# A change to a kernel

A Trainium2 kernel in raw Bass. Each change is traced through the code before it is run; then its result is given, and at the end why.

## The inputs

The reference program's inputs, by name, type and shape:

~~~text
L0_attn_hidden_states: float32 [1, 4096, 256]
L0_attn_Wq: float32 [256, 256]
L0_attn_bq: float32 [256]
L0_attn_Wk: float32 [256, 256]
L0_attn_bk: float32 [256]
L0_attn_Wv: float32 [256, 256]
L0_attn_bv: float32 [256]
L0_attn_Wo: float32 [256, 256]
L0_attn_bo: float32 [256]
L0_attn_rel_W: float32 [3, 512]
L0_attn_rel_b: float32 [3]
L0_attn_logical_bias: float32 [16, 3]
L0_attn_gate_W: float32 [16, 256]
L0_attn_gate_b: float32 [16]
L0_ffn_Wg: float32 [256, 8]
L0_ffn_W1: float32 [8, 256, 1024]
L0_ffn_b1: float32 [8, 1024]
L0_ffn_W2: float32 [8, 1024, 256]
L0_ffn_b2: float32 [8, 256]
~~~

## The kernel

This version passes the check below. Parts that the changes do not touch are left out, as marked.

~~~python
from contextlib import ExitStack
import concourse.bass as bass
from concourse import mybir
F32 = mybir.dt.float32
F16 = mybir.dt.float16
U32 = mybir.dt.uint32
I32 = mybir.dt.int32
ALU = mybir.AluOpType
ACT = mybir.ActivationFunctionType
AX = mybir.AxisListType
P = 128
S, D, H, HD = 4096, 256, 16, 16
NT = S // P
KC = D // P
PAIRS = H // 2
HH = H // 2
NB, BI = 8, 16
IS = P // 2
JU = 512
UNITS = S // JU
SPU = 2 * JU // P
STEPS = 2 * NT
VW = HD + 1
VPAD = H * VW + 15
E, F, TOP = 8, 1024, 2
FT = F // P
TB = 512
BT = TB // P
NBLK = (TOP * S - E) // TB + E
PAD = NT // 2
GT = 4
GROUPS = NT // GT
EPS = 1e-5
EXP_MAX = 43.0
M_ROW = 6 * BI
ROWS = M_ROW + BI
MXU = S // 512
PAIRN = PAIRS * MXU
MX_RING = 3
AHEAD = 16
START = 2 * (PAIRN + AHEAD)
OUT_AT = 1
M_UNIT = 6
R_AHEAD, D_AHEAD = 4, 3
CLAMP_SLOT, ACC_SLOT = 1, 0
UNROLL, LOOPS = 10, 3
C_MAPS = (12, 13)
def step_ring(jt, slot):
    return START + 4 * jt + 2 * slot + (1 if jt > OUT_AT else 0)
def step_bank(jt, slot):
    return step_ring(jt, slot) % MX_RING
OUT_RING = START + 4 * OUT_AT + 4
OUT_BANK = OUT_RING % MX_RING
def in_chunks(eng, chunk):
    with eng.Fori(0, LOOPS) as turn:
        for n in range(UNROLL):
            chunk(turn * UNROLL + n, n % 2, turn * (UNROLL // 2) + n // 2 + 1, False)
    for c in range(LOOPS * UNROLL, NT):
        chunk(c, c % 2, c // 2 + 1, c == NT - 1)
def by_block(tokens):
    return tokens.rearrange("o (t i b) d -> (o b) i t d", i=BI, b=NB)
def bank_owner(jobs, n, ring=8):
    if n < ring:
        return None
    eng = jobs[n - ring]
    return eng, sum(1 for e in jobs[:n - ring + 1] if e == eng)
def identity_into(nc, pool, t, zeroed, made):
    nc.gpsimd.memset(t, 0.0).then_inc(zeroed, 1)
    pool.wait_ge(zeroed, 1)
    nc.gpsimd.affine_select(out=t, in_=t, compare_op=ALU.not_equal, fill=1.0, base=0,
                            pattern=[[-1, P]], channel_multiplier=1).then_inc(made, 1)
def project_inputs(nc, kst, vp, hidden, wqT, bq, wkT, bk, wvT, bv, relT, rel_b, lbT, gwT, gate_b,
                   q_dram, c_dram, const_dram, dj_dram):
    with ExitStack() as ctx:
        def sb(name, shape, dt=F32):
            return ctx.enter_context(nc.sbuf_tensor("a_" + name, shape, dt))
        def sem(name):
            return ctx.enter_context(nc.semaphore("a_" + name))
        ps = ctx.enter_context(nc.psum_tensor("a_ps", [P, 8, 512], F32))
# ... lines 80 to 123 left out
        at = {job: n for n, job in enumerate(kinds)}
        qk_order = [j for k, j in kinds if k == "QK"]
        freed = {"act": act_job, "dve": dve_job}
        N_W = 14
        block = ctx.enter_context(nc.Block())
        def act_before(n):
            return sum(1 for e in jobs[:n] if e == "act")
        def dve_before(n):
            return sum(1 for e in jobs[:n] if e == "dve")
        def parts_of(m):
            return {2: own_room, 3: rooms[:, 0], 0: rooms[:, 1], 1: own_room}[m]
        @block.sync
        def _(sp):
# ... lines 137 to 157 left out
            for part, t in ((0, chi), (1, chi), (2, clo)):
                for k in range(2):
                    for b in range(NB):
                        sp.dma_start(c_dram[:, part, k].rearrange("x (i b) h -> b i x h", b=NB)[b],
                                     t[BI * b:BI * b + BI, k]).then_inc(stored, 16)
            for j in range(8):
                sp.wait_ge(act_job, act_before(at["DJ", j]) + 1)
# ... lines 165 to 167 left out
            for m in (2, 3):
                sp.wait_ge(k_filled[m], 16 * 32)
            sp.wait_ge(stored, 16 * (32 + 1 + 6 * NB))
        @block.gpsimd
        def _(pool):
            identity_into(nc, pool, ident[:, :], zeroed, ident_made)
            nc.gpsimd.memset(vp[:, :, 0:H * VW].rearrange("p t (h w) -> p t h w", w=VW)[:, :, :, HD:VW], 1.0).then_inc(ones_made, 1)
            nc.gpsimd.memset(vp[:, :, H * VW:VPAD], 0.0).then_inc(ones_made, 1)
        @block.vector
        def _(dve):
            chain = [0]
            def link(ins):
                chain[0] += 1
                ins.then_inc(dve_step, 1)
                dve.wait_ge(dve_step, chain[0])
            def normalise(q):
                dve.wait_ge(std_done, q + 1)
                link(nc.vector.reciprocal(rstd[:, 8 * q:8 * q + 8], std[:, 8 * q:8 * q + 8]))
                for t in range(8 * q, 8 * q + 8):
                    nc.vector.tensor_scalar(x[:, t], x[:, t], mv[:, t, 0:1], rstd[:, t:t + 1], ALU.subtract,
                                            ALU.mult).then_inc(xn_done, 1)
# ... lines 189 to 203 left out
            def coefficients():
# ... lines 205 to 208 left out
                nc.vector.tensor_tensor(consts[:, :, 4:4 + H], gate[:, :, :],
                                        mb[:, :].unsqueeze(1).broadcast_to([P, NT, H]), ALU.mult).then_inc(consts_done, 1)
                for k in range(2):
                    link(nc.vector.tensor_tensor(g[:, :, 0:H], gate[:, :, :],
                                                 lbd[:, k].unsqueeze(1).broadcast_to([P, NT, H]), ALU.mult))
                    link(nc.vector.tensor_copy(chi[:, k], g[:, :, 0:H]))
                    nc.vector.tensor_tensor(clo[:, k], g[:, :, 0:H], chi[:, k], ALU.subtract).then_inc(c_done, 1)
                    dve.wait_ge(c_done, k + 1)
            def job(n):
# ... lines 218 to 221 left out
                if kind == "QK":
                    m, tb = j // 8, j % 8
                    cols = slice(tb * 512, tb * 512 + 512)
                    dve.wait_ge(hi_done, qk_order.index(j) + 1)
                    if j == 8:
# ... lines 227 to 234 left out
                if kind == "V":
                    if j == 0:
                        dve.wait_ge(ones_made, 2)
                    dst = vp[:, 2 * j:2 * j + 2, 0:H * VW].rearrange("p t (h w) -> p t h w", w=VW)
                    for t in range(2):
                        ins = nc.vector.tensor_tensor(dst[:, t, :, 0:HD],
                                                      bank[:, t * D:t * D + D].rearrange("p (h w) -> p h w", w=HD),
                                                      bvb[:, :].rearrange("p (h w) -> p h w", w=HD), ALU.add)
                    ins.then_inc(dve_job, 1)
                if kind == "G":
                    w = NT // 2 * (H + 4)
                    nc.vector.tensor_tensor(g[:, j * 16:j * 16 + 16, :],
                                            bank[:, 0:w].rearrange("p (t n) -> p t n", n=H + 4),
                                            gb[:, :].unsqueeze(1).broadcast_to([P, 16, H + 4]), ALU.add).then_inc(dve_job, 1)
            done = 0
            for q in range(6):
                if q < 4:
                    dve.wait_ge(x_in[q], 16 * NB)
                    for t in range(8):
                        nc.vector.bn_stats(stats[:, t], x[:, 8 * q + t]).then_inc(dve_step, 1)
# ... lines 255 to 276 left out
        def _(act):
            for dst, src in ((wq[:, 1], wkT.rearrange("(c p) n -> p c n", p=P)),
# ... lines 279 to 290 left out
                             (bvb[:, :], bv.partition_broadcast(P))):
                act.dma_start(dst, src, allow_slow_non_contiguous=True).then_inc(w_in, 16)
            def deviations(q):
                act.wait_ge(var_done, q + 1)
                nc.scalar.activation(std[:, 8 * q:8 * q + 8], rstd[:, 8 * q:8 * q + 8], ACT.Sqrt).then_inc(std_done, 1)
# ... lines 296 to 336 left out
        def _(pe):
            pe.wait_ge(ident_made, 1)
            for n, (kind, j) in enumerate(kinds):
# ... lines 340 to 342 left out
                if kind == "T":
                    c, tb = j % 2, j // 2
                    pe.wait_ge(xn_done, 4 * tb + 4)
                    for t in range(4):
                        ins = pe.transpose(ps[:, n % 8, t * P:t * P + P], x[:, 4 * tb + t, c * P:c * P + P], ident[:, :])
                if kind == "QK":
                    m, tb = j // 8, j % 8
# ... lines 350 to 356 left out
                    for c in range(KC):
                        ins = pe.matmul(ps[:, n % 8, :], wq[:, m // 2, c, (m % 2) * P:(m % 2) * P + P],
                                        xnT[:, c, tb * 512:tb * 512 + 512], start=(c == 0), stop=(c == KC - 1))
                if kind == "G":
                    if j == 0:
                        pe.wait_ge(wts_done, 10)
                    for t in range(16):
                        tile = 16 * j + t
                        for c in range(KC):
                            ins = pe.matmul(ps[:, n % 8, t * (H + 4):(t + 1) * (H + 4)], xnT[:, c, tile * P:tile * P + P],
                                            gw[:, c, :], start=(c == 0), stop=(c == KC - 1))
                if kind == "DJ":
                    for c in range(KC):
                        ins = pe.matmul(ps[0:3, n % 8, :], wdj[:, c, :], xnT[:, c, j * 512:j * 512 + 512],
                                        start=(c == 0), stop=(c == KC - 1))
                if kind == "V":
                    for t in range(2):
                        tile = 2 * j + t
                        for c in range(KC):
                            ins = pe.matmul(ps[:, n % 8, t * D:t * D + D], xnT[:, c, tile * P:tile * P + P],
                                            wv[:, c, :], start=(c == 0), stop=(c == KC - 1))
                ins.then_inc(pe_job, 1)
def attend(nc, kst, vp, dj_dram, q_dram, c_dram, const_dram, m_dram, att_dram):
    with ExitStack() as ctx:
        def sb(name, shape, dt=F32):
            return ctx.enter_context(nc.sbuf_tensor("b_" + name, shape, dt))
        def sem(name):
            return ctx.enter_context(nc.semaphore("b_" + name))
        sc = ctx.enter_context(nc.psum_tensor("b_sc", [P, 2, 2, 512], F32))
        mx = ctx.enter_context(nc.psum_tensor("b_mx", [P, MX_RING, 512], F32))
        acc = ctx.enter_context(nc.psum_tensor("b_acc", [P, 4, P], F32))
        dj = sb("dj", [P, 2, 3, JU])
        rst = sb("rst", [ROWS, 2, NB, JU], F16)
        pr = sb("pr", [P, 2, 2, HH * P])
        qm = sb("qm", [P, 2, 2, PAIRS, P], F16)
        qx = sb("qx", [P, 2, PAIRS, P], F16)
        cm = sb("cm", [ROWS, 2, 2, NB, HH, BI], F16)
        cval = sb("cval", [ROWS, 2, NB, H], F16)
        eye = sb("eye", [ROWS, BI], F16)
        ident = sb("ident", [P, P])
        const = sb("const", [P, 2, H + 4])
# ... lines 398 to 407 left out
        names = ("zeroed", "ident_made", "eye_made", "q_zeroed", "ones_made", "att_zeroed",
                 "q_in", "qx_in0", "qx_in1", "m_out", "m_in", "dj_in0", "dj_in1", "const_in0", "const_in1", "cval_in0", "cval_in1", "c_made",
                 "scores_ready", "p_ready", "pv_done", "mx_ready", "mx_used", "m_step", "m_neg",
                 "d_ready", "e_ready", "sum_ready", "ln_ready", "r_ready", "hi_ready", "lo_ready",
                 "r_in0", "r_in1",
# ... lines 413 to 415 left out
        def waited(sp):
            sp.sem_inc(s["sp_waited"], 1)
        def parts_twice(x, ab, part):
            return q_dram[bass.ds(x, 1), ab, part].rearrange("o r q t -> o r (q t)").broadcast_to([2, BI, PAIRS * P])
        def sp_q(sp, x, par):
            for ab in range(2):
                for part in range(2):
                    row = 64 * ab + 32 * part
                    sp.dma_start(qm[row:row + 32, par, ab].rearrange("r q t -> r (q t)"),
                                 parts_twice(x, ab, part)).then_inc(s["q_in"], 16)
        def sp_qx(sp, x, par):
            for ab in range(2):
                for part in range(2):
                    row = 64 * ab + 32 * part
                    sp.dma_start(qx[row:row + 32, par].rearrange("r q t -> r (q t)"),
                                 parts_twice(x, ab, part)).then_inc(s[f"qx_in{par}"], 16)
        def sp_dj(sp, u):
            sp.dma_start(dj[:, u % 2], dj_dram[:, u * JU:u * JU + JU].partition_broadcast(P)).then_inc(s[f"dj_in{u % 2}"], 16)
        def sp_consts(sp, x, par):
            sp.dma_start(cval[0:M_ROW, par].rearrange("r b h -> r (b h)"),
                         c_dram[bass.ds(x, 1)].rearrange("o a k (i b) h -> (o a k i) (b h)", b=NB)).then_inc(s[f"cval_in{par}"], 16)
            sp.dma_start(const[:, par, 0:4],
                         const_dram[bass.ds(x, 1)].rearrange("o (b i) n -> (o i) b n", b=NB)[:, :, 0:4]).then_inc(s[f"const_in{par}"], 16)
            sp.dma_start(const[:, par, 4:4 + H],
                         const_dram[bass.ds(x, 1)].rearrange("o p n -> (o p) n")[:, 4:4 + H]).then_inc(s[f"const_in{par}"], 16)
        def sp_r(sp, x, u, k):
            sp.wait_ge(s["lo_ready"], 16 * x + 2 * u + k + 1)
            waited(sp)
            for part, t in enumerate((rhi, rlo, rhi)):
                row = 32 * part + BI * k
                sp.dma_start(rst[row:row + BI, u % 2], t[:, 2 * (u % 2) + k, :]).then_inc(s[f"r_in{u % 2}"], 16)
        def sp_att(sp, c):
            sp.wait_ge(s["att_made"], c + 1)
            waited(sp)
            sp.dma_start(att_dram[bass.ds(c, 1)].rearrange("o p n -> (o p) n"),
                         att[:, :, :].rearrange("p h w -> p (h w)")).then_inc(s["att_out"], 16)
        def sp_m_out(sp, x):
            sp.wait_ge(s["m_neg"], x + 1)
            waited(sp)
            sp.dma_start(m_dram[:, :], m16[:, :]).then_inc(s["m_out"], 16)
        def sp_m_in(sp, x, par):
            sp.wait_ge(s["m_out"], 16 * x + 16)
            waited(sp)
            sp.dma_start(cval[M_ROW:M_ROW + BI, par], m_dram.rearrange("(b i) h -> i b h", i=BI)).then_inc(s["m_in"], 16)
        @block.sync
        def _(sp):
# ... lines 462 to 470 left out
            sp.dma_start(att_dram[0], att[:, :, :].rearrange("p h w -> p (h w)")).then_inc(s["att_out"], 16)
            for u in range(2, 4):
                sp.wait_ge(s["d_ready"], 4 * (u - 1))
                sp_dj(sp, u)
            for k in range(2):
                sp_r(sp, 0, 0, k)
            sp_m_out(sp, 0)
            sp_m_in(sp, 0, 0)
            def chunk(c, par, nth, last):
                more = not last and not (isinstance(c, int) and c + 2 >= NT)
                for u in range(UNITS):
                    sp.wait_ge(s["scores_ready"], STEPS * c + max(SPU * u, 1))
                    waited(sp)
                    for k in range(2):
                        if u + 1 < UNITS:
                            sp_r(sp, c, u + 1, k)
                        elif not last:
                            sp_r(sp, c + 1, 0, k)
                    if u + 4 < UNITS or not last:
                        sp.wait_ge(s["d_ready"], 32 * c + 4 * u + 12)
                        waited(sp)
                        sp_dj(sp, (u + 4) % UNITS)
                    if u == 1:
                        sp_att(sp, c)
                    if u == 2 and not last:
                        sp_q(sp, c + 1, 1 - par)
                    if u == 3 and more:
                        sp.wait_ge(s["c_made"], 2 * c + 2)
                        waited(sp)
                        sp_qx(sp, c + 2, par)
                    if u == M_UNIT and not last:
                        sp_m_out(sp, c + 1)
                        sp_m_in(sp, c + 1, 1 - par)
                    if u + 1 == UNITS and more:
                        sp_consts(sp, c + 2, par)
            in_chunks(sp, chunk)
            sp_att(sp, NT)
            sp.wait_ge(s["att_out"], 16 * NT + 32)
        def pool_c(pool, x, par, nth, half):
            if half == 0:
                pool.wait_ge(s[f"cval_in{par}"], 16 * nth)
                pool.wait_ge(s["m_in"], 16 * (x + 1))
                if not (isinstance(x, int) and x < 2):
                    pool.wait_ge(s["scores_ready"], STEPS * (x - 1))
            nc.gpsimd.tensor_tensor(cm[:, par, half],
                                    cval[:, par, :, HH * half:HH * half + HH].unsqueeze(3).broadcast_to([ROWS, NB, HH, BI]),
                                    eye[:, :].unsqueeze(1).unsqueeze(1).broadcast_to([ROWS, NB, HH, BI]),
                                    ALU.mult).then_inc(s["c_made"], 1)
        def pool_r(pool, x, g):
            u, k = g // 2, g % 2
            n = 16 * x + g
            pool.wait_ge(s["e_ready"], 2 * n + 2)
            nc.gpsimd.tensor_tensor(ex[:, k, 0], ex[:, k, 0], ex[:, k, 1], ALU.add).then_inc(s["sum_ready"], 1)
            pool.wait_ge(s["r_ready"], n + 1)
            if not (isinstance(x, int) and x == 0 and u < 2):
                pool.wait_ge(s[f"r_in{u % 2}"], 96 * (UNITS // 2 * x + u // 2))
            pool.sem_inc(s["pool_waited"], 1)
            slot = 2 * (u % 2) + k
            nc.gpsimd.tensor_copy(rhi[:, slot], ex[:, k, 0]).then_inc(s["hi_ready"], 1)
            pool.wait_ge(s["hi_ready"], n + 1)
            nc.gpsimd.tensor_tensor(rlo[:, slot], ex[:, k, 0], rhi[:, slot], ALU.subtract).then_inc(s["lo_ready"], 1)
        @block.gpsimd
        def _(pool):
            identity_into(nc, pool, ident[:, :], s["zeroed"], s["ident_made"])
            nc.gpsimd.memset(qm[:, :, :, :, :], 0.0).then_inc(s["q_zeroed"], 1)
            nc.gpsimd.memset(att[:, :, :], 0.0).then_inc(s["att_zeroed"], 1)
            nc.gpsimd.memset(eye[:, :], 0.0).then_inc(s["eye_made"], 1)
            for n in range(ROWS // BI):
                pool.wait_ge(s["eye_made"], n + 1)
                nc.gpsimd.affine_select(out=eye[:, :], in_=eye[:, :], compare_op=ALU.not_equal, fill=1.0,
                                        base=-BI * n, pattern=[[-1, BI]], channel_multiplier=1).then_inc(s["eye_made"], 1)
            pool.wait_ge(s["eye_made"], ROWS // BI + 1)
            for g in range(R_AHEAD):
                pool_r(pool, 0, g)
            for half in range(2):
                pool_c(pool, 0, 0, 1, half)
            def chunk(c, par, nth, last):
                for turn in range(2 * UNITS):
                    g = turn + R_AHEAD
                    if g < 2 * UNITS:
                        pool_r(pool, c, g)
                    elif not last:
                        pool_r(pool, c + 1, g - 2 * UNITS)
                    if turn in C_MAPS and not last:
                        pool_c(pool, c + 1, 1 - par, nth + par, C_MAPS.index(turn))
            in_chunks(pool, chunk)
        def act_r_exp(act, x, n):
            g, k = 16 * x + n, n % 2
            act.wait_ge(s["d_ready"], 2 * g + 2)
            if not (isinstance(g, int) and g < 2):
                act.wait_ge(s["lo_ready"], g - 1)
            for i, sign in enumerate(((1.0, 1.0), (-1.0, 1.0))[k]):
                nc.scalar.activation(ex[:, k, i], dl[:, k, i], ACT.Exp, scale=sign).then_inc(s["e_ready"], 1)
        def act_r_inv(act, x, n):
            g, k = 16 * x + n, n % 2
            act.wait_ge(s["sum_ready"], g + 1)
            nc.scalar.activation(ex[:, k, 0], ex[:, k, 0], ACT.Ln, bias=1.0).then_inc(s["ln_ready"], 1)
            act.wait_ge(s["ln_ready"], g + 1)
            nc.scalar.activation(ex[:, k, 0], ex[:, k, 0], ACT.Exp, scale=-1.0).then_inc(s["r_ready"], 1)
        @block.scalar
        def _(act):
# ... lines 572 to 575 left out
            def chunk(c, par, nth, last):
                for jt in range(NT):
                    for half in range(2):
                        act.wait_ge(s["scores_ready"], STEPS * c + 2 * jt + half + 1)
                        nc.scalar.activation(pr[:, jt % 2, half, :], sc[:, half].rearrange("p a b -> p (a b)"),
                                             ACT.Exp).then_inc(s["p_ready"], 1)
                    g = jt // 2 + R_AHEAD
                    if g < 2 * UNITS:
                        (act_r_inv if jt % 2 else act_r_exp)(act, c, g)
                    elif not last:
                        (act_r_inv if jt % 2 else act_r_exp)(act, c + 1, g - 2 * UNITS)
            in_chunks(act, chunk)
        def dve_d(dve, x, par, nth, g, n):
# ... lines 589 to 593 left out
            done = 2 * (16 * x + g) + n
            if not (isinstance(done, int) and done < 4):
                dve.wait_ge(s["e_ready"], done - 3)
            d, b, limit, op = (((0, 0, EXP_MAX, ALU.min), (1, 1, EXP_MAX, ALU.min)),
# ... lines 598 to 600 left out
        def dve_pair(dve, x, n, bank):
            for ab in range(2):
                dve.wait_ge(s["mx_ready"], 2 * PAIRN * x + 2 * n + ab + 1)
                head, part = 2 * (n // MXU) + ab, n % MXU
                nc.vector.tensor_reduce(mxp[:, head, part:part + 1], mx[:, (bank + ab) % MX_RING, :], AX.X,
                                        ALU.max).then_inc(s["mx_used"], 1)
        def dve_m(dve, x, par, nth):
            dve.wait_ge(s["mx_used"], 2 * PAIRN * (x + 1))
            nc.vector.tensor_reduce(mrow[:, :], mxp[:, :, :], AX.X, ALU.max).then_inc(s["m_step"], 1)
            dve.wait_ge(s["m_step"], x + 1)
            if not (isinstance(x, int) and x == 0):
                dve.wait_ge(s["m_in"], 16 * x)
            nc.vector.scalar_tensor_tensor(out=m16[:, :], in0=mrow[:, :], scalar=-1.0, in1=const[:, par, 4:4 + H],
                                           op0=ALU.mult, op1=ALU.subtract).then_inc(s["m_neg"], 1)
        def dve_acc(dve, c):
            dve.wait_ge(s["pv_done"], NT * c + NT)
            dve.wait_ge(s["o_turned"], c + 1)
            nc.vector.tensor_copy(oT[:, :, :], acc[:, :, :]).then_inc(s["acc_read"], 1)
        def dve_out(dve, c):
            dve.wait_ge(s["o_turned"], c + 1)
            t = mx[:, OUT_BANK, :].rearrange("p (g w) -> p g w", w=32)
            nc.vector.reciprocal(rl[:, :], t[:, :, HD]).then_inc(s["att_step"], 1)
            dve.wait_ge(s["att_step"], c + 1)
            dve.wait_ge(s["att_out"], 16 * c + 16)
            nc.vector.tensor_tensor(att[:, :, :], t[:, :, 0:HD], rl[:, :].unsqueeze(2).broadcast_to([P, H, HD]),
                                    ALU.mult).then_inc(s["att_made"], 1)
        @block.vector
        def _(dve):
            nc.vector.memset(oT[:, :, :], 1.0).then_inc(s["acc_read"], 1)
            nc.vector.memset(rst[M_ROW:M_ROW + BI, :, :, :], 1.0).then_inc(s["ones_made"], 1)
            for n in range(PAIRN):
                if n % 2 == 0 and n < 2 * R_AHEAD:
                    for k in range(2):
                        dve_d(dve, 0, 0, 1, n // 2, k)
                dve_pair(dve, 0, n, 2 * n)
            dve_m(dve, 0, 0, 1)
            for n in range(AHEAD):
                dve_pair(dve, 1, n, 2 * PAIRN + 2 * n)
            for n in range(D_AHEAD):
                dve_d(dve, 0, 0, 1, R_AHEAD + n // 2, n % 2)
            def chunk(c, par, nth, last):
                more = not last and not (isinstance(c, int) and c + 2 >= NT)
                for jt in range(NT):
                    for slot in range(2):
                        n = 2 * jt + slot + AHEAD
                        if n < PAIRN and not last:
                            dve_pair(dve, c + 1, n, step_bank(jt, slot))
                        elif n >= PAIRN and more:
                            dve_pair(dve, c + 2, n - PAIRN, step_bank(jt, slot))
                        if slot == CLAMP_SLOT:
                            g, k = R_AHEAD + (jt + D_AHEAD) // 2, (jt + D_AHEAD) % 2
                            if g < 2 * UNITS:
                                dve_d(dve, c, par, nth, g, k)
                            elif not last:
                                dve_d(dve, c + 1, 1 - par, nth + par, g - 2 * UNITS, k)
                        if n + 1 == PAIRN and not last:
                            dve_m(dve, c + 1, 1 - par, nth + par)
                        if jt == NT - 1 and slot == ACC_SLOT:
                            dve_acc(dve, c)
                    if jt == OUT_AT:
                        dve_out(dve, c)
            in_chunks(dve, chunk)
            dve_out(dve, NT)
        def pe_scores(pe, c, par, jt, half):
            u, j0 = jt // 4, jt % 4 * P
            if jt == 0 and half == 0:
                pe.wait_ge(s["q_in"], 64 * c + 64)
            if not (isinstance(c, int) and c == 0 and jt == 0):
                pe.wait_ge(s["p_ready"], STEPS * c + 2 * jt + half - 1)
            for p in range(4):
                pair = 4 * half + p
                for side in range(2):
                    pe.matmul(sc[:, half, side, p * P:p * P + P], kst[:, pair, jt * P:jt * P + P],
                              qm[:, par, :, pair, side * IS:side * IS + IS], start=(p == 0), stop=False,
                              skip_group_check=True)
            if jt == 0:
                pe.wait_ge(s["c_made"], 2 * c + half + 1)
            if jt % 4 == 0 and half == 0:
                pe.wait_ge(s[f"r_in{u % 2}"], 96 * (UNITS // 2 * c + u // 2 + 1))
            for b in range(NB):
                side, i0 = b // (NB // 2), b % (NB // 2) * BI
                out = sc[:, half, side, :].rearrange("p (h i) -> p h i", h=HH)[:, :, i0:i0 + BI]
                ins = pe.matmul(out, rst[:, u % 2, b, j0:j0 + P], cm[:, par, half, b], start=False,
                                stop=(b % (NB // 2) == NB // 2 - 1), skip_group_check=True)
            ins.then_inc(s["scores_ready"], 1)
        def pe_pair(pe, x, par, nth, n, bank):
            pair, j0 = n // MXU, n % MXU * 512
            if n == 0:
                pe.wait_ge(s[f"qx_in{par}"], 64 * nth)
            for ab in range(2):
                rows = slice(64 * ab, 64 * ab + 64)
                pe.matmul(mx[:, (bank + ab) % MX_RING, :], qx[rows, par, pair, :], kst[rows, pair, j0:j0 + 512],
                          start=True, stop=True).then_inc(s["mx_ready"], 1)
        def pe_step_pair(pe, c, par, nth, jt, slot, last, more):
            n = 2 * jt + slot + AHEAD
            if n < PAIRN and not last or n >= PAIRN and more:
                unit = 2 * PAIRN * c + START + 4 * jt + 2 * slot
                since = step_ring(jt, slot) - OUT_RING
                pe.wait_ge(s["mx_used"], unit if since == 1 else unit - 1)
                if since == 3:
                    pe.wait_ge(s["att_made"], c + 1)
            if n < PAIRN and not last:
                pe_pair(pe, c + 1, 1 - par, nth + par, n, step_bank(jt, slot))
            elif n >= PAIRN and more:
                pe_pair(pe, c + 2, par, nth + 1, n - PAIRN, step_bank(jt, slot))
        def pe_pv(pe, c, jt):
            if jt == 0:
                pe.wait_ge(s["acc_read"], c + 1)
            for half in range(2):
                pe.wait_ge(s["p_ready"], STEPS * c + 2 * jt + half + 1)
                for k in range(HH):
                    h = HH * half + k
                    ins = pe.matmul(acc[32 * (h % 4):32 * (h % 4) + 32, h // 4, :], vp[:, jt, VW * h:VW * h + 32],
                                    pr[:, jt % 2, half].rearrange("p (a h i) -> p h a i", a=2, h=HH)[:, k],
                                    start=(jt == 0 and half == 0 and k < 4), stop=(jt == NT - 1), skip_group_check=True)
            ins.then_inc(s["pv_done"], 1)
        def pe_out(pe, c, used):
            pe.wait_ge(s["mx_used"], used)
            pe.wait_ge(s["acc_read"], c + 1)
            for g in range(4):
                ins = pe.transpose(mx[:, OUT_BANK, g * P:g * P + P], oT[:, g, :], ident[:, :])
            ins.then_inc(s["o_turned"], 1)
        @block.tensor
        def _(pe):
            pe.wait_ge(s["ident_made"], 1)
            for x, count in ((0, PAIRN), (1, AHEAD)):
                for n in range(count):
                    if 2 * PAIRN * x + 2 * n >= MX_RING - 1:
                        pe.wait_ge(s["mx_used"], 2 * PAIRN * x + 2 * n - 1)
                    pe_pair(pe, x, x, 1, n, 2 * PAIRN * x + 2 * n)
            pe.wait_ge(s["ones_made"], 1)
            for half in range(2):
                pe_scores(pe, 0, 0, 0, half)
            def chunk(c, par, nth, last):
                more = not last and not (isinstance(c, int) and c + 2 >= NT)
                for jt in range(NT):
                    if jt < NT - 1:
                        for half in range(2):
                            pe_scores(pe, c, par, jt + 1, half)
                    elif not last:
                        for half in range(2):
                            pe_scores(pe, c + 1, 1 - par, 0, half)
                    pe_step_pair(pe, c, par, nth, jt, 0, last, more)
                    pe_pv(pe, c, jt)
                    pe_step_pair(pe, c, par, nth, jt, 1, last, more)
                    if jt == OUT_AT:
                        pe_out(pe, c, 2 * PAIRN * NT if last else 2 * PAIRN * c + START + 4 * jt + 2)
            in_chunks(pe, chunk)
            pe_out(pe, NT, 2 * PAIRN * NT)
def experts(nc, hidden, woT, bo, wg, w1, b1, w2, b2, att_dram, xs_dram, ys_dram, out):
    with ExitStack() as ctx:
        def sb(name, shape, dt=F32):
            return ctx.enter_context(nc.sbuf_tensor("c_" + name, shape, dt))
        def sem(name):
            return ctx.enter_context(nc.semaphore("c_" + name))
        ps = ctx.enter_context(nc.psum_tensor("c_ps", [P, 8, 512], F32))
        x1 = sb("x1", [P, NT, D])
        a_room = sb("a", [P, NT * D])
        a = a_room[:, :].rearrange("p (t d) -> p t d", t=NT)
        hT = a_room[:, :].bitcast(F16).rearrange("p (o v f t) -> p o v f t", o=2, v=2, f=FT)
        aT_room = sb("aT", [P, KC * S])
        aT = aT_room[:, :].rearrange("p (c s) -> p c s", c=KC)
        picked = (aT_room[:, :].rearrange("p (t d) -> p t d", t=NT), a)
        wo = sb("wo", [P, KC, D])
        wgs = sb("wgs", [P, KC, E])
        bob = sb("bob", [P, D])
        ident = sb("ident", [P, P])
        earlier = sb("earlier", [P, P])
        ones = sb("ones", [P, P])
        zeros = sb("zeros", [P, D])
        stats = sb("stats", [P, NT, 6])
        mv = sb("mv", [P, NT, 2])
        std = sb("std", [P, NT])
        rstd = sb("rstd", [P, NT])
        lg = sb("lg", [P, NT, E])
        top = sb("top", [P, NT, 8])
        topi = sb("topi", [P, NT, 8], U32)
        topf = sb("topf", [P, NT, TOP])
        iota_i = sb("iota_i", [P, NBLK], I32)
        iota_f = sb("iota_f", [P, NBLK])
        diff = sb("diff", [P, NT])
        e_diff = sb("e_diff", [P, NT])
        pw = sb("pw", [P, TOP, NT])
        chosen = sb("chosen", [P, TOP, NT, E])
        mask = sb("mask", [P, NT, E])
        upto = [sb(f"upto{n}", [P, PAD + NT, E]) for n in range(2)]
        steps8 = sb("steps8", [P, 8])
# ... lines 788 to 817 left out
        for par in range(2):
# ... lines 819 to 827 left out
        def before(eng, n):
            return sum(1 for e in jobs[:n] if e == eng)
        N_W = 3
        block = ctx.enter_context(nc.Block())
        def fetch_x(sp, b):
            if b >= 2:
                sp.wait_ge(s["x_turned"], KC * (b - 1))
            sp.dma_start(xb[:, b % 2].rearrange("p t d -> p (t d)"),
                         xs_dram[b * TB:b * TB + TB].rearrange("(p t) d -> p (t d)", t=BT)).then_inc(s[f"x_in{b % 2}"], 16)
        def fetch_first(sp, b):
            par = b % 2
            e = sp.value_load(blk_e[0:1, b:b + 1], min_val=0, max_val=E - 1)
            if b >= 1:
                sp.wait_ge(s["w1_lo"], b)
            if b >= 4:
                sp.wait_ge(s["relu_done"], FT * (b - 3))
            sp.dma_start(w1r[:, :].rearrange("p (c f) -> p c f", c=KC),
                         w1[bass.ds(e, 1)].rearrange("o (c p) f -> p (o c) f", p=P)).then_inc(s[f"w1_in{par}"], 16)
            sp.dma_start(b1b[:, b % 4], b1[bass.ds(e, 1)].rearrange("o (p f) -> (o p) f", f=FT)).then_inc(s[f"w1_in{par}"], 16)
        def fetch_second(sp, b):
            par = b % 2
            e = sp.value_load(blk_e[0:1, b:b + 1], min_val=0, max_val=E - 1)
            if b >= 1:
                sp.wait_ge(s["w2_lo"], b)
            if b >= 4:
                sp.wait_ge(s["y_done"], BT * (b - 3))
            sp.dma_start(w2r[:, :], w2[bass.ds(e, 1)].rearrange("o (p f) d -> (o p) (f d)", f=FT)).then_inc(s[f"w2_in{par}"], 16)
            sp.dma_start(b2b[:, b % 4], b2[bass.ds(e, 1)].broadcast_to([P, D])).then_inc(s[f"w2_in{par}"], 16)
        def store(sp, b):
            sp.wait_ge(s["y_done"], BT * (b + 1))
            sp.dma_start(ys_dram[b * TB:b * TB + TB].rearrange("(p t) d -> p (t d)", t=BT),
                         y[:, b % 2].rearrange("p t d -> p (t d)")).then_inc(s[f"y_out{b % 2}"], 16)
        @block.sync
        def _(sp):
# ... lines 862 to 865 left out
            for q in range(4):
                t = slice(8 * q, 8 * q + 8)
                sp.dma_start(a[:, t, :], att_dram.rearrange("t p d -> p t d")[:, t, :]).then_inc(s[f"a_in{q}"], 16)
                for b in range(NB):
                    sp.dma_start(x1[BI * b:BI * b + BI, t, :], by_block(hidden)[b, :, t, :]).then_inc(s[f"h_in{q}"], 16)
            sp.wait_ge(s["zeroed"], 1)
            for b in range(NBLK):
                sp.dma_start(xs_dram[b * TB:b * TB + TB].rearrange("(p t) d -> p t d", t=BT),
                             zeros[:, :].unsqueeze(1).broadcast_to([P, BT, D])).then_inc(s["zero_out"], 16)
            sp.wait_ge(s["blk_made"], 1)
            fetch_first(sp, 0)
# ... lines 877 to 887 left out
            for g in range(GROUPS):
                t = slice(g * GT, g * GT + GT)
                sp.wait_ge(s["added"], TOP * GT * (g + 1))
                for b in range(NB):
                    sp.dma_start(by_block(out)[b, :, t, :], x1[BI * b:BI * b + BI, t, :]).then_inc(s["stored"], 16)
            sp.wait_ge(s["stored"], 16 * NB * GROUPS)
        def split_lo(eng, unit, b, raw, parts, hi, lo):
            eng.wait_ge(s[hi], b + 1)
            unit.tensor_tensor(parts[:, b % 2, 1].rearrange("p a b -> p (a b)"), raw[:, :],
                                    parts[:, b % 2, 0].rearrange("p a b -> p (a b)"), ALU.subtract).then_inc(s[lo], 1)
        @block.gpsimd
        def _(pool):
# ... lines 900 to 912 left out
            for t in range(0, NT, 4):
                if t % 8 == 0:
                    pool.wait_ge(s[f"h_in{t // 8}"], 16 * NB)
                nc.gpsimd.tensor_tensor(x1[:, t:t + 4, :], x1[:, t:t + 4, :],
                                        bob[:, :].unsqueeze(1).broadcast_to([P, 4, D]), ALU.add).then_inc(s["bias_added"], 1)
            pool.wait_ge(s["pos_made"], 1)
            pool.wait_ge(s["xn_done"], NT)
# ... lines 920 to 940 left out
        def choose(dve, link):
# ... lines 942 to 950 left out
            link(nc.vector.tensor_copy(topf[:, :, :], topi[:, :, 0:TOP]))
            experts_b = iota_f[:, 0:E].unsqueeze(1).broadcast_to([P, NT, E])
            for r in range(TOP):
                ins = nc.vector.tensor_tensor(chosen[:, r], experts_b, topf[:, :, r:r + 1].broadcast_to([P, NT, E]), ALU.is_equal)
                link(ins)
            nc.vector.tensor_tensor(mask[:, :, :], chosen[:, 0], chosen[:, 1], ALU.add).then_inc(s["mask_made"], 1)
            dve.wait_ge(s["exp_done"], 1)
# ... lines 958 to 960 left out
            link(nc.vector.tensor_scalar(steps8[:, :], iota_f[:, 0:8], float(TB), None, ALU.mult))
            link(nc.vector.tensor_tensor(below[:, :, :], iota_f[:, 0:E].unsqueeze(2).broadcast_to([P, E, E]),
                                         iota_f[:, 0:E].unsqueeze(1).broadcast_to([P, E, E]), ALU.is_gt))
            dve.wait_ge(s["ranks_done"], 1)
            within = ps[:, 0, 0:NT * E].rearrange("p (t e) -> p t e", e=E)
# ... lines 966 to 972 left out
            summed = upto[src]
            link(nc.vector.tensor_tensor(cmp[:, :, :], summed[:, PAD + NT - 1, :].unsqueeze(2).broadcast_to([P, E, 8]),
                                         steps8[:, :].unsqueeze(1).broadcast_to([P, E, 8]), ALU.is_gt))
            link(nc.vector.tensor_reduce(nblk[:, :], cmp[:, :, :], AX.X, ALU.add))
            link(nc.vector.tensor_tensor(below[:, :, :], below[:, :, :],
                                         nblk[:, :].unsqueeze(1).broadcast_to([P, E, E]), ALU.mult))
            link(nc.vector.tensor_reduce(first_blk[:, :], below[:, :, :], AX.X, ALU.add))
            link(nc.vector.tensor_tensor(slot[:, :, :], summed[:, PAD - 1:PAD + NT - 1, :], within, ALU.add))
            link(nc.vector.scalar_tensor_tensor(out=slot[:, :, :], in0=first_blk[:, :].unsqueeze(1).broadcast_to([P, NT, E]),
                                                scalar=float(TB), in1=slot[:, :, :], op0=ALU.mult, op1=ALU.add))
            for r in range(TOP):
# ... lines 984 to 986 left out
            nc.vector.tensor_copy(pos[:, :, :], pos_f[:, :, :]).then_inc(s["pos_made"], 1)
            link(nc.vector.tensor_tensor(blk_cmp[:, :, :], iota_f[0:1, :].unsqueeze(2).broadcast_to([1, NBLK, E]),
                                         first_blk[0:1, :].unsqueeze(1).broadcast_to([1, NBLK, E]), ALU.is_ge))
            link(nc.vector.tensor_reduce(blk_f[:, :], blk_cmp[:, :, :], AX.X, ALU.add))
            link(nc.vector.tensor_scalar(blk_f[:, :], blk_f[:, :], -1.0, None, ALU.add))
            nc.vector.tensor_copy(blk_e[:, :], blk_f[:, :]).then_inc(s["blk_made"], 1)
        def split_x(dve, b):
            for c in range(KC):
                dve.wait_ge(s["x_hi"], KC * b + c + 1)
                nc.vector.tensor_tensor(xT[:, b % 2, 1, c], ps[:, 6 + c, :], xT[:, b % 2, 0, c],
                                        ALU.subtract).then_inc(s["x_lo"], 1)
        def split_h(dve, b, f):
            n = b * FT + f
            dve.wait_ge(s["relu_done"], n + 1)
            nc.vector.tensor_copy(hT[:, b % 2, 0, f], h32[:, n % 2]).then_inc(s["h_split"], 1)
            dve.wait_ge(s["h_split"], 2 * n + 1)
            nc.vector.tensor_tensor(hT[:, b % 2, 1, f], h32[:, n % 2], hT[:, b % 2, 0, f],
                                    ALU.subtract).then_inc(s["h_split"], 1)
        def add_bias(dve, b, t):
            par, nth = b % 2, b // 2
            if t == 0:
                dve.wait_ge(s[f"w2_in{par}"], 32 * nth + 32)
                if nth:
                    dve.wait_ge(s[f"y_out{par}"], 16 * nth)
            d = BT * b + t
            dve.wait_ge(s["down_done"], d + 1)
            nc.vector.tensor_tensor(y[:, par, t], ps[:, 4 + d % 2, 0:D], b2b[:, b % 4], ALU.add).then_inc(s["y_done"], 1)
        @block.vector
        def _(dve):
            chain = [0]
            def link(ins):
                chain[0] += 1
                ins.then_inc(s["dve_step"], 1)
                dve.wait_ge(s["dve_step"], chain[0])
            def layer_stats(j):
                for t in (2 * j, 2 * j + 1):
                    nc.vector.bn_stats(stats[:, t], x1[:, t]).then_inc(s["dve_step"], 1)
                    chain[0] += 1
# ... lines 1025 to 1078 left out
        def split_hi(act, b, raw, parts, arrived, hi):
            act.wait_ge(s[f"{arrived}{b % 2}"], 32 * (b // 2) + 32)
            nc.scalar.copy(parts[:, b % 2, 0].rearrange("p a b -> p (a b)"), raw[:, :]).then_inc(s[hi], 1)
        def take_x(act, b):
            if b >= 2:
                act.wait_ge(s["up_done"], FT * (b - 1))
            for c in range(KC):
                act.wait_ge(s["x_turned"], KC * b + c + 1)
                nc.scalar.copy(xT[:, b % 2, 0, c], ps[:, 6 + c, :]).then_inc(s["x_hi"], 1)
# ... lines 1088 to 1119 left out
        def turn_x(pe, b):
            pe.wait_ge(s[f"x_in{b % 2}"], 16 * (b // 2) + 16)
            if b >= 1:
                pe.wait_ge(s["x_lo"], KC * b)
            for c in range(KC):
                for t in range(BT):
                    ins = pe.transpose(ps[:, 6 + c, t * P:t * P + P], xb[:, b % 2, t, c * P:c * P + P], ident[:, :])
                ins.then_inc(s["x_turned"], 1)
        parts = ((0, 0), (1, 0), (0, 1))
        def up(pe, b, f):
            n = b * FT + f
            if n >= 4:
                pe.wait_ge(s["relu_done"], n - 3)
            for c in range(KC):
                for wp, xp in parts:
                    ins = pe.matmul(ps[:, n % 4, :], w1p[:, b % 2, wp, c, f:F:FT], xT[:, b % 2, xp, c],
                                    start=(c == 0 and wp == 0 and xp == 0), stop=(c == KC - 1 and xp == 1))
            ins.then_inc(s["up_done"], 1)
        def down(pe, b, t):
            d = BT * b + t
            if d >= 2:
                pe.wait_ge(s["y_done"], d - 1)
            for f in range(FT):
                for hp, wp in parts:
                    ins = pe.matmul(ps[:, 4 + d % 2, 0:D], hT[:, b % 2, hp, f, t * P:t * P + P],
                                    w2p[:, b % 2, wp, f, :], start=(f == 0 and hp == 0 and wp == 0),
                                    stop=(f == FT - 1 and wp == 1))
            ins.then_inc(s["down_done"], 1)
        @block.tensor
        def _(pe):
            pe.wait_ge(s["w_in"], 16 * N_W)
            pe.wait_ge(s["ident_made"], 1)
            for n, (kind, j) in enumerate(kinds):
# ... lines 1153 to 1172 left out
                if kind == "G":
                    for t in range(NT):
                        for c in range(KC):
                            ins = pe.matmul(ps[:, n % 8, t * E:t * E + E], aT[:, c, t * P:t * P + P], wgs[:, c, :],
                                            start=(c == 0), stop=(c == KC - 1))
                ins.then_inc(s["pe_job"], 1)
            pe.wait_ge(s["dve_job"], before("dve", len(kinds)))
            pe.wait_ge(s["act_job"], before("act", len(kinds)))
# ... lines 1181 to 1183 left out
            pe.matmul(ps[:, 0, 0:NT * E], earlier[:, :], flat, start=True, stop=True)
            pe.matmul(ps[:, 1, 0:NT * E], ones[:, :], flat, start=True, stop=True).then_inc(s["ranks_done"], 1)
            turn_x(pe, 0)
            pe.wait_ge(s["pos_made"], 1)
# ... lines 1188 to 1202 left out
def preln_attention_moe_kernel(nc, hidden, wqT, bq, wkT, bk, wvT, bv, woT, bo, relT, rel_b, lbT, gwT, gate_b,
                               wg, w1, b1, w2, b2, out):
    with ExitStack() as ctx:
        def dram(name, shape, dt=F32):
            return nc.dram_tensor(name, shape, dt, kind="Internal").ap()
# ... lines 1208 to 1213 left out
        with ExitStack() as attention:
            kst = attention.enter_context(nc.sbuf_tensor("kst", [P, PAIRS, S], F16))
            vp = attention.enter_context(nc.sbuf_tensor("vp", [P, NT, VPAD], F32))
# ... lines 1217 to 1222 left out
_INS = [("L0_attn_hidden_states", False), ("L0_attn_Wq", True), ("L0_attn_bq", False), ("L0_attn_Wk", True),
# ... lines 1224 to 1227 left out
def kernel(**inputs):
# ... lines 1229 to 1234 left out
    for name, turned in _INS:
# ... lines 1236 to 1238 left out
        args.append(nc.dram_tensor(f"in_{name}_dram", a.shape, _mybir.dt.from_np(a.dtype), kind="ExternalInput").ap())
    args.append(nc.dram_tensor("out_0_dram", (1, S, D), _mybir.dt.float32, kind="ExternalOutput").ap())
# ... lines 1241 to 1244 left out
~~~

## The check

Each version is built for the chip and then run in the instruction-level simulator with its race detector on. The run must end, and the outputs must be finite and agree with the reference within bounds. A version can fail by a data race, a semaphore race, a deadlock, NaN or inf, wrong values, a read of memory that it has not written, or a refusal by the build. The simulator fills memory that was never written with NaN and refuses most reads of bytes that still belong to an earlier tile.

## Change 1, to the kernel above

~~~diff
--- before.py
+++ after.py
@@ -661,18 +661,21 @@
                         dve_out(dve, c)
             in_chunks(dve, chunk)
             dve_out(dve, NT)
-        def pe_scores(pe, c, par, jt, half):
-            u, j0 = jt // 4, jt % 4 * P
+        def pe_products(pe, c, par, jt, half):
             if jt == 0 and half == 0:
                 pe.wait_ge(s["q_in"], 64 * c + 64)
             if not (isinstance(c, int) and c == 0 and jt == 0):
                 pe.wait_ge(s["p_ready"], STEPS * c + 2 * jt + half - 1)
             for p in range(4):
                 pair = 4 * half + p
-                for side in range(2):
-                    pe.matmul(sc[:, half, side, p * P:p * P + P], kst[:, pair, jt * P:jt * P + P],
-                              qm[:, par, :, pair, side * IS:side * IS + IS], start=(p == 0), stop=False,
-                              skip_group_check=True)
+                for turn in range(2):
+                    for ab in range(2):
+                        side, rows = (turn + ab) % 2, slice(64 * ab, 64 * ab + 64)
+                        pe.matmul(sc[:, half, side, p * P + ab * IS:p * P + ab * IS + IS],
+                                  kst[rows, pair, jt * P:jt * P + P], qm[rows, par, ab, pair, side * IS:side * IS + IS],
+                                  start=(p == 0 and turn == 0), stop=False, skip_group_check=True)
+        def pe_relation(pe, c, par, jt, half):
+            u, j0 = jt // 4, jt % 4 * P
             if jt == 0:
                 pe.wait_ge(s["c_made"], 2 * c + half + 1)
             if jt % 4 == 0 and half == 0:
@@ -683,6 +686,11 @@
                 ins = pe.matmul(out, rst[:, u % 2, b, j0:j0 + P], cm[:, par, half, b], start=False,
                                 stop=(b % (NB // 2) == NB // 2 - 1), skip_group_check=True)
             ins.then_inc(s["scores_ready"], 1)
+        def pe_scores(pe, c, par, jt):
+            for half in range(2):
+                pe_products(pe, c, par, jt, half)
+            for half in range(2):
+                pe_relation(pe, c, par, jt, half)
         def pe_pair(pe, x, par, nth, n, bank):
             pair, j0 = n // MXU, n % MXU * 512
             if n == 0:
@@ -729,17 +737,14 @@
                         pe.wait_ge(s["mx_used"], 2 * PAIRN * x + 2 * n - 1)
                     pe_pair(pe, x, x, 1, n, 2 * PAIRN * x + 2 * n)
             pe.wait_ge(s["ones_made"], 1)
-            for half in range(2):
-                pe_scores(pe, 0, 0, 0, half)
+            pe_scores(pe, 0, 0, 0)
             def chunk(c, par, nth, last):
                 more = not last and not (isinstance(c, int) and c + 2 >= NT)
                 for jt in range(NT):
                     if jt < NT - 1:
-                        for half in range(2):
-                            pe_scores(pe, c, par, jt + 1, half)
+                        pe_scores(pe, c, par, jt + 1)
                     elif not last:
-                        for half in range(2):
-                            pe_scores(pe, c + 1, 1 - par, 0, half)
+                        pe_scores(pe, c + 1, 1 - par, 0)
                     pe_step_pair(pe, c, par, nth, jt, 0, last, more)
                     pe_pv(pe, c, jt)
                     pe_step_pair(pe, c, par, nth, jt, 1, last, more)
~~~

### Trace

1. Hunks in order.
- `pe_scores(pe, c, par, jt, half)` loses its product loop to `pe_products`. Each K=128, N=128 matmul becomes two K=64, N=64 matmuls on `rows = slice(64 * ab, 64 * ab + 64)`. Touched: `sc`, `kst`, `qm`, waits `q_in` and `p_ready`.
- `start=(p == 0)` becomes `start=(p == 0 and turn == 0)`.
- `pe_relation` holds the remaining body: waits `c_made` and `r_in`, increment `scores_ready`.
- A new `pe_scores(pe, c, par, jt)` runs products for halves 0 and 1, then relation for halves 0 and 1.
- The call before the loops and the two calls in `chunk` drop their `half` loop.

2. Columns and values. The old rhs `qm[:, par, :, pair, side * IS:side * IS + IS]` is [128, 2, 64], so column `p*128 + 64*ab + i` held the sum over all 128 rows. `sp_q` fills only rows `64 * ab + 32 * part` for that `ab`, and the memset zeroes the rest, so the dropped half contributed zeros. The new output `p * P + ab * IS` names the same columns: p=0 gives 0..63 and 64..127, and p=3 gives 384..447 and 448..511. All eight ab/p blocks of a bank are written once. The `(h i)` view in the relation, with h = 2p+ab, still matches.

3. Operand legality. `kst[rows, pair, ...]` and `qm[rows, ...]` both start at partition 0 or 64 with 64 rows, both F16. `pe_pair` already feeds `kst[rows, ...]` in this form. The output has 128 partitions and 64 fp32 columns within one bank. Nothing here is new in kind, and no new buffer is allocated.

4. Start flags. Does each bank get its bits cleared exactly once, before anything that should survive? For p=0 the sequence is: turn 0, ab 0, side 0, start; turn 0, ab 1, side 1, start; turn 1, ab 0, side 1, no start; turn 1, ab 1, side 0, no start. By the Trainium skill's page on PSUM, `first_mm` clears bits over the whole bank on the written quadrants, and a later matmul without it overwrites where the bit is clear. Side 0 columns 64..127 and side 1 columns 0..63 are therefore overwritten, and p=1..3 likewise. The relation then accumulates on set bits. If issue order held for the writes, the numbers would be right.

5. Semaphores against the reorder. Products at jt=1, c=0 wait `p_ready` 1 for half 0 and 2 for half 1. Those are ACT's reads of `sc[:, 0]` and `sc[:, 1]` for jt=0, so each half is free before its start. Relation half 0 now sits behind the half 1 wait. ACT runs half 0 and half 1 of one jt with only a `scores_ready` wait between them, and the PE issued both increments in the previous call. At the chunk change, jt=31 to the next chunk's jt=0, the waits are 64(c+1)-1 and 64(c+1), satisfied in the same way. No cycle appears.

6. Consumers of the counters. `scores_ready` still rises once per half, half 0 first, on the last relation matmul. SP's reload of `rst` at 64c+8u still follows every relation of the earlier unit. `sp_q(sp, c + 1, 1 - par)` at u=2 follows all products on that parity. `c_made` at 2c+1 and 2c+2, and the `r_in` wait under `half == 0`, moved intact into `pe_relation`. `pr` reuse still follows `pe_pv` of two tiles before, because those scores are issued after it. Nothing is lost here.

7. ACT against PE banks. `sc` has four banks: half 0 sides 0 and 1, half 1 sides 0 and 1. While ACT reads half 0 after its relation, the PE writes half 1 banks. No overlap.

8. PE against PE. The old matmuls used all rows, so no two of them could run side by side in the array. Now they lie in two row tiles, rows 0..63 and 64..127. Does any bank receive writes from both tiles with nothing between? For half 0:
- M1: ab 0, side 0.
- M2: ab 1, side 1.
- M3: ab 0, side 1.
- M4: ab 1, side 0.
- M5 (p=1): ab 0, side 0.

The expression `side = (turn + ab) % 2` keeps M1 and M2 in different banks. M2 and M3, however, are neighbours, from rows 64..127 and rows 0..63, both into `sc[:, 0, 1]`. M4 and M5 repeat this on `sc[:, 0, 0]`. The last pair at p=3 ends with ab 0 on side 1 and ab 1 on side 0, and half 1 repeats the pattern in its own banks.

9. Does the queue order close it? The Trainium skill's TensorE page says matmuls in different row groups run concurrently, starting about 4 ns apart and finishing in order. M3 shares rows with M1, so it can begin as M1 leaves, while M2 is still streaming its tail into the same bank. The Trainium skill's PSUM page says different row tiles cannot access one bank at the same time, that software must synchronise them, and that measured writes of this kind into one bank × quadrant raise a collision at four or more fp32 columns. Here there are 64 columns over all four quadrants. Disjoint columns do not help, since the hazard is by bank and quadrant.

10. Is there a wait between M2 and M3? Inside `for turn` and `for ab` there is only `pe.matmul`. The last wait before them is `p_ready`, ahead of the p loop, and the next is `c_made` or `r_in` in `pe_relation`. By contrast `pe_pair` sends ab 0 and ab 1 to `(bank + ab) % MX_RING`, and its callers wait on `mx_used` before a bank returns. The product loop has no counterpart.

11. Remaining places. The relation uses 112 rows, spanning both tiles, so it is not two tiles of one mode. `pe_pv` and the step pairs use other banks. The first call, `pe_scores(pe, 0, 0, 0)`, already contains M1..M4, so the conflict stands there.

12. Weighing. Values, flags, waits and space hold. The one fault is unordered writes by two row tiles into one `sc` bank, at the first tile of chunk 0 and at every later one. Alternating sides separates M1 from M2 but not M2 from M3. The forecast is a PSUM bank conflict reported as a race; the doubt is whether the detector treats row tiles on one queue as concurrent.

Verdict before the run: it fails with a data race (chance of passing: 36 in 100).

### Result

The version failed with a data race.

~~~text
PsumBankConflict: PSUM bank conflict (core 0): PE WRITE(b_sc) and the earlier PE WRITE(b_sc) both use PSUM bank 1, partitions 0-31, and nothing orders them: the earlier instruction is PE instruction #434 and engine PE is only synchronized with PE instructions through #429. PSUM collision: two Tensor Engine matmuls from different row tiles (stationary operands at SBUF partitions 64 and 0, tiling mode 64x128) write the same PSUM bank quadrant (partitions 0-127 and 0-127) without ordering. The PE array runs different row tiles of one tiling mode concurrently; on trn2 this is NRT error 1004 (PSUM_COLLISION) at 4 or more fp32 columns per matmul and silently wrong sums at 1-2 columns.
Prior Instruction I-20696 :  PE Matmult out=[dt.float32@b_sc_set+576:[[2048, 128], [1, 64]]] in=[dt.float16@b_qm_set+263232:[[4096, 64], [1, 64]], dt.float16@kst_set+2097152:[[32768, 64], [1, 128]]] start_tensor_calc=True stop_tensor_calc=False tile_size=(64, 128) tile_position=(64, 0) 
Current Instruction I-20697 :  PE Matmult out=[dt.float32@b_sc_set+512:[[2048, 128], [1, 64]]] in=[dt.float16@b_qm_set+64:[[4096, 64], [1, 64]], dt.float16@kst_set:[[32768, 64], [1, 128]]] start_tensor_calc=False stop_tensor_calc=False tile_size=(64, 128) tile_position=(0, 0) 
~~~

## Trying a fix

Steps 8 to 10 found it: #434 is M2, rows 64..127 at +576, and the current write is M3, rows 0..63 at +512, both in `sc[:, 0, 1]`, bank 1. A repair must put a completion wait between the two turns.

~~~diff
--- before.py
+++ after.py
@@ -409,5 +409,5 @@
                  "q_in", "qx_in0", "qx_in1", "m_out", "m_in", "dj_in0", "dj_in1", "const_in0", "const_in1", "cval_in0", "cval_in1", "c_made",
                  "scores_ready", "p_ready", "pv_done", "mx_ready", "mx_used", "m_step", "m_neg",
-                 "d_ready", "e_ready", "sum_ready", "ln_ready", "r_ready", "hi_ready", "lo_ready",
+                 "d_ready", "e_ready", "sum_ready", "ln_ready", "r_ready", "hi_ready", "lo_ready", "turn_done",
                  "r_in0", "r_in1",
                  "acc_read", "o_turned", "att_step", "att_made", "att_out", "sp_waited", "pool_waited")
@@ -667,12 +667,16 @@
             if not (isinstance(c, int) and c == 0 and jt == 0):
                 pe.wait_ge(s["p_ready"], STEPS * c + 2 * jt + half - 1)
-            for p in range(4):
-                pair = 4 * half + p
-                for turn in range(2):
+            for turn in range(2):
+                if turn == 1:
+                    pe.wait_ge(s["turn_done"], STEPS * c + 2 * jt + half + 1)
+                for p in range(4):
+                    pair = 4 * half + p
                     for ab in range(2):
                         side, rows = (turn + ab) % 2, slice(64 * ab, 64 * ab + 64)
-                        pe.matmul(sc[:, half, side, p * P + ab * IS:p * P + ab * IS + IS],
-                                  kst[rows, pair, jt * P:jt * P + P], qm[rows, par, ab, pair, side * IS:side * IS + IS],
-                                  start=(p == 0 and turn == 0), stop=False, skip_group_check=True)
+                        ins = pe.matmul(sc[:, half, side, p * P + ab * IS:p * P + ab * IS + IS],
+                                        kst[rows, pair, jt * P:jt * P + P], qm[rows, par, ab, pair, side * IS:side * IS + IS],
+                                        start=(p == 0 and turn == 0), stop=False, skip_group_check=True)
+                if turn == 0:
+                    ins.then_inc(s["turn_done"], 1)
         def pe_relation(pe, c, par, jt, half):
             u, j0 = jt // 4, jt % 4 * P
~~~

Within a turn each row tile now keeps its own bank, and the banks swap only after `turn_done`. Matmuls finish in order, so the increment on the last one covers the whole turn. Each bank is still cleared once, first. New risks are one more semaphore, likely created from `names`, a count of one per half, and the relation matmuls, which follow the 64-row tiles into the same banks in another tiling mode with no wait. These look small. Chance of passing: 85 in 100.

The patched version passed the check.

The run confirms that the `turn_done` wait, with the `turn` loop moved outside the `p` loop, cures the fault. The move matters: it leaves one handover of banks per half, where the old nesting had another at each step of `p` (M4 to M5). The PE now waits for turn 0's products once per half, giving up overlap where the turns meet; within a turn both row tiles may still run together. The word "must" before the patch is too strict: full-height products would need no such wait. The forecast's relation "with no wait" is false for half 0: half 1's `turn_done` wait lies between half 0's products and its relation, and covers those products because matmuls finish in order. For half 1 no wait covers the products of turn 1; the `c_made` and `r_in` waits at some tiles do not. Those products and the relation are not row tiles of one tiling mode. That `names` creates the semaphore was a guess at left-out lines. The patched version was not run on a chip.

## Why change 1 failed

The rule comes from the message and from the Trainium skill's PSUM page: different row tiles of one tiling mode may not write one bank quadrant at the same time, and software must order them. Before the change, the K=128 products filled all rows, so no second row tile existed there.

A chip would be harmed: the PSUM page measured error 1004 at four or more fp32 columns, and these write 64. This kernel on a chip: not run.

The trace in hindsight. The forecast was right. Step 8 decided it, and steps 9 and 10 closed the ordering.

Step 10 is false at "The last wait before them is `p_ready`". In the failing call c = 0 and jt = 0 skip that wait, and `q_in` is the last one. Its "the next is `c_made` or `r_in`" fails in every call but the first: after half 0's products comes half 1's `p_ready`. Neither slip puts a wait between M2 and M3.

Step 6 is false at u = 0: "at 64c+8u"; `max(SPU * u, 1)` gives 64c + 1. The step's conclusion holds, since that wait is the later one.

The result settles step 12's doubt: the detector does treat row tiles on one queue as concurrent. The patched version shows that, with the loops swapped, one completion wait between the turns is order enough for it.

To carry over. When a full-height matmul is split into row tiles, list the writes as (row tile, PSUM bank and quadrant) pairs and check that no bank quadrant passes from one row tile to another of the same tiling mode without a wait or an explicit drain that covers the earlier write's completion; alternating banks inside each pair of matmuls does not cover the boundary between pairs.
